# A change to a kernel

A Trainium2 kernel in raw Bass. Each change is traced through the code before it is run; then its result is given, and at the end why.

## The inputs

The reference program's inputs, by name, type and shape:

~~~text
x: float32 [32, 128, 256]
ctx_1024: float32 [32, 128, 256]
mask_BxSxS2_bk1: bool [32, 128, 128]
mask_SxS2_bk0: bool [128, 128]
L0_attn_Wq: float32 [256, 256]
L0_attn_bq: float32 [256]
L0_attn_Wk: float32 [256, 256]
L0_attn_bk: float32 [256]
L0_attn_Wv: float32 [256, 256]
L0_attn_bv: float32 [256]
L0_attn_Wo: float32 [256, 256]
L0_attn_bo: float32 [256]
L0_ffn_w_gate: float32 [704, 256]
L0_ffn_w_up: float32 [704, 256]
L0_ffn_w_down: float32 [256, 704]
L1_attn_ln1_g: float32 [256]
L1_attn_ln1_b: float32 [256]
L1_attn_ln2_g: float32 [256]
L1_attn_ln2_b: float32 [256]
L1_attn_Wqkv: float32 [256, 768]
L1_attn_Wo: float32 [256, 256]
L1_attn_W1: float32 [256, 1024]
L1_attn_b1: float32 [1024]
L1_attn_W2: float32 [1024, 256]
L1_attn_b2: float32 [256]
L1_xattn_wq: float32 [256, 256]
L1_xattn_bq: float32 [256]
L1_xattn_wk: float32 [256, 256]
L1_xattn_bk: float32 [256]
L1_xattn_wv: float32 [256, 256]
L1_xattn_bv: float32 [256]
L1_xattn_wo: float32 [256, 256]
L1_xattn_bo: float32 [256]
L1_ffn_w_gate: float32 [768, 256]
L1_ffn_w_up: float32 [768, 256]
L1_ffn_w_down: float32 [256, 768]
~~~

## The kernel

This version passes the check below. Parts that the changes do not touch are left out, as marked.

~~~python
from contextlib import ExitStack
import numpy as np
import concourse.bass as bass
from concourse import mybir
F32 = mybir.dt.float32
F16 = mybir.dt.float16
BF16 = mybir.dt.bfloat16
U32 = mybir.dt.uint32
U8 = mybir.dt.uint8
ALU = mybir.AluOpType
ACT = mybir.ActivationFunctionType
AX = mybir.AxisListType
P = 128
D = 256
KD = D // P
HEADS = 16
DH = D // HEADS
SLOT = 32
PER = P // SLOT
QUADS = HEADS // PER
GROUP = P // DH
NB = 32
STREAMS = 2
ITER = NB // STREAMS
# ... lines 25 to 27 left out
FG = 1024
FGC = FG // P
F8 = 768
F8C = F8 // P
EPS = 1e-5
Q_SCALE = DH ** -0.5
MASK_ADD = -10000.0
MASK_OUT = -float(2 ** 100)
ROUND = 1.5 * 2 ** 23
ROUND4 = 1.5 * 2 ** 22
TIES_DOWN = 1.0 - 2.0 ** -24
QMAX16 = 32767.0
TINY = 1e-12
ATTENTION = dict(stats=1, scale=1, xn=1, xT_ps=1, xT=1, qk_ps=1, qT=1, kT=1, kbd=1, kbd_hi=1, v=1, s_ps=4, shift=4,
                 prob=4, pT_ps=4, pT=4, o_ps=1, oT=1, otok_ps=1, o=1, onT_ps=1, onT=1, out_ps=1, x_new=1)
COUNTS = {
    "self": dict(ATTENTION, xbias=1),
    "cross": dict(ATTENTION, maskf=1, kbd=0, kbd_hi=0, kT=0, xT_ps=0, xT=0, onT_ps=0, onT=0, out_ps=0),
    "ffn4": dict(stats=1, scale=1, xn=1, xT_ps=1, xT=1, gu_ps=1, act=1, h=1, hT_ps=1, hT=1, out_ps=1, x_new=1),
    "rope": dict(ATTENTION, stats=2, scale=2, kT=0, qkrot=1, qkT_ps=1),
    "gelu": dict(stats=1, scale=1, xn=1, xT_ps=1, xT=1, hT_ps=2, hT=1, out_ps=1, xbias=1, x_new=1),
    "cross2": dict(ATTENTION, xbias=1),
    "q_in": dict(stats=1, scale=1),
    "q_up": dict(xn=1, xT_ps=1, xT=1, gu_ps=1, act=1, mx=1),
    "q_gate": dict(h=1, act=1, mx=1),
    "q_mul": dict(xload=1, gu_ps=1, act=1, mx=1),
    "q_down": dict(h=1, hT_ps=1, hT=1, out_ps=1, x_new=1),
}
ORDER = ["self", "cross", "ffn4", "rope", "gelu", "cross2", "q_in", "q_up", "q_gate", "q_mul", "q_down"]
class Signal:
    def __init__(self, name, sems, stages):
        self.name, self.sems, self.stages = name, sems, stages
    def value(self, stage, i, n):
        before = sum(ITER * COUNTS[s].get(self.name, 0) for s in self.stages[:self.stages.index(stage)])
        return i * COUNTS[stage].get(self.name, 0) + (before + n)
    def total(self, stage):
        return self.value(stage, ITER, 0)
class OwnSteps:
    def __init__(self, engine, sem):
        self.engine, self.sem, self.base, self.n = engine, sem, 0, 0
    def step(self, instruction):
        instruction.then_inc(self.sem, 1)
        self.n += 1
        return self.base + self.n
    def wait(self, value):
        self.engine.wait_ge(self.sem, value)
    def loop(self, i, each, trips=ITER):
        self.start, self.each, self.trips = self.base + self.n, each, trips
        self.base, self.n = i * each + self.start, 0
    def end(self):
        assert self.n == self.each, (self.n, self.each)
        self.base, self.n = self.start + self.trips * self.each, 0
def decoder(nc, w, out, stages=ORDER):
    ctx = ExitStack()
    with ctx:
        def sb(name, shape, dt=F32):
            return ctx.enter_context(nc.sbuf_tensor(name, shape, dt))
        def sem(name):
            return ctx.enter_context(nc.semaphore(name))
# ... lines 87 to 110 left out
        def cut(n):
            v = arena[:, at[0]:at[0] + n]
            at[0] += n
            return v
        S = [dict() for _ in range(STREAMS)]
        for s in range(STREAMS):
# ... lines 117 to 124 left out
            b["oT"], b["on"] = cut(QUADS * P), cut(D)
            b["onT"] = cut(D).rearrange("p (c t) -> p c t", c=KD)
            b["rot_a"], b["rot_b"], b["qk"] = cut(2 * D), cut(2 * D), cut(2 * D)
            b["ctxT"], b["ctx"] = cut(D).rearrange("p (c t) -> p c t", c=KD), cut(D)
# ... lines 129 to 147 left out
        w4d = y_res[:, 11:17, :]
        assert KD * 2 * F4 == 11 * D and F4C == 6
        def attention_weights(r):
            return [r[:, a * KD * D:(a + 1) * KD * D].rearrange("p (k n) -> p k n", k=KD) for a in range(4)]
        att_w = {"self": attention_weights(region[0]), "rope": attention_weights(region[1]),
                 "cross2": attention_weights(region[1])}
        w_qk2 = region[1][:, 0:2 * KD * D].rearrange("p (k n) -> p k n", k=KD)
        w_g1 = region[0][:, 0:2048].rearrange("p (k n) -> p k n", k=KD)
        w_g2 = region[0][:, 2048:4096].rearrange("p (k n) -> p k n", k=FGC)
        banks = [ctx.enter_context(nc.psum_tensor(f"banks{s}", [P, 4, 512], F32)) for s in range(STREAMS)]
# ... lines 158 to 172 left out
        def wait(eng, stage, name, s, i, n):
            eng.wait_ge(sg[name].sems[s], sg[name].value(stage, i, n))
        def raised(name, s, instruction):
            instruction.then_inc(sg[name].sems[s], 1)
        def phases(engine, phase, own=None, each=0):
            phase(0, 0, None, 0, 1)
            with engine.Fori(0, ITER - 2) as i:
                if own:
                    own.loop(i, each, ITER - 2)
                phase(1, i, i, i + 1, i + 1)
                phase(0, i + 1, i, i + 1, i + 2)
                if own:
                    own.end()
            phase(1, ITER - 2, ITER - 2, ITER - 1, ITER - 1)
            phase(0, ITER - 1, ITER - 2, ITER - 1, None)
            phase(1, ITER - 1, ITER - 1, None, None)
        has = lambda st: st in stages
        kinds = [k for k in ("self", "cross", "ffn4", "rope", "gelu", "cross2") if has(k)]
        both = range(STREAMS)
        WQ = [("g4", F4, True), ("u4", F4, True), ("d4", D, True), ("g8", F8, False), ("u8", F8, False), ("d8", D, False)]
# ... lines 193 to 202 left out
        bank = lambda k: banks[k // 4][:, k % 4, :]
# ... lines 204 to 230 left out
        def _(sp):
            for n, (name, nrow, _) in enumerate(WQ):
# ... lines 233 to 241 left out
                if n == 0:
                    sp.dma_start(x_res[:, :, :], w["x"].rearrange("b p d -> p b d")).then_inc(x_in, 16)
            if has("cross"):
                with sp.Fori(0, ITER) as i:
                    for s in both:
                        t = i * 2 + s
                        wait(sp, "cross", "s_ps", s, i, 0)
                        sp.wait_ge(consts, 5)
                        for h in range(GROUP):
# ... lines 251 to 256 left out
            if has("gelu"):
                if has("self"):
                    for s in both:
                        sp.wait_ge(sg["x_new"].sems[s], sg["x_new"].total("self"))
                sp.wait_ge(wa_in, 16 * 4)
                sp.dma_start(w_g1, w["W1"].rearrange("(k p) n -> p k n", p=P)).then_inc(wa_in, 16)
                sp.dma_start(w_g2, w["W2"].rearrange("(k p) n -> p k n", p=P)).then_inc(wa_in, 16)
            if has("cross2"):
                if has("rope"):
                    for s in both:
                        sp.wait_ge(sg["x_new"].sems[s], sg["x_new"].total("rope"))
                for dst, n in zip(att_w["cross2"], ("wq3", "wk3", "wv3", "wo3")):
                    sp.dma_start(dst, w[n].rearrange("(k p) n -> p k n", p=P)).then_inc(wb_in, 16)
                if has("gelu"):
                    for s in both:
                        sp.wait_ge(sg["x_new"].sems[s], sg["x_new"].total("gelu"))
                with sp.Fori(0, ITER) as i:
                    for s in both:
# ... lines 275 to 279 left out
            if has("q_down"):
                with sp.Fori(0, ITER) as i:
                    for s in both:
                        wait(sp, "q_down", "x_new", s, i, 1)
                        sp.dma_start(out[bass.ds(i * 2 + s, 1), :, :].rearrange("b p d -> p (b d)"),
                                     x_res[:, bass.ds(i * 2 + s, 1), :].rearrange("p b d -> p (b d)")).then_inc(stored, 16)
                sp.wait_ge(stored, 16 * NB)
            else:
                for s in both:
                    sp.wait_ge(sg["x_new"].sems[s], sg["x_new"].total(stages[-1]))
                sp.dma_start(out.rearrange("b p d -> p b d"), x_res[:, :, :]).then_inc(stored, 16)
                sp.wait_ge(stored, 16)
        @block.gpsimd
        def _(pool):
# ... lines 294 to 324 left out
            def row_scale(stage, s, i, n):
                wait(pool, stage, "stats", s, i, n)
                t = own.step(g.tensor_tensor(S[s]["ve"][:, :], S[s]["mv"][:, 1:2], eps_col[:, :], ALU.add))
                own.wait(t)
                if stage == "cross":
                    t = own.step(g.tensor_tensor(S[s]["ve"][:, :], S[s]["ve"][:, :], minus_half[:, :], ALU.pow))
                    own.wait(t)
                    raised("scale", s, g.tensor_tensor(S[s]["rstd"][:, :], S[s]["ve"][:, :], quarter[:, :], ALU.mult))
                else:
                    raised("scale", s, g.tensor_tensor(S[s]["rstd"][:, :], S[s]["ve"][:, :], minus_half[:, :], ALU.pow))
            pool.wait_ge(params_in, 16 * n_params)
            for st in stages:
                if st in ("self", "cross", "rope", "cross2"):
                    def next_rows(s, i):
                        for n in range(COUNTS[st]["stats"]):
                            row_scale(st, s, i, n + 1)
                        if st in ("self", "cross2"):
                            wait(pool, st, "xn", s, i, 1)
                            xt = x_res[:, bass.ds(i * 2 + s, 1), :].rearrange("p b d -> p (b d)")
                            raised("xbias", s, g.tensor_tensor(xt, xt, rows["bo0" if st == "self" else "bo3"][:, :], ALU.add))
                    def spread_keys(s, i):
                        if st != "cross":
                            wait(pool, st, "qT" if st == "rope" else "kT", s, i, 1)
                            raised("kbd_hi", s, g.tensor_tensor(S[s]["kbd"][:, 1], S[s]["kT"][:, 1:2, :].to_broadcast([P, GROUP, P]),
                                                                own_head[:, :].unsqueeze(2).to_broadcast([P, GROUP, P]), ALU.mult))
                    def phase(s, i, back, front, ahead):
                        if ahead is not None:
                            next_rows(s, ahead)
                        if front is not None:
                            spread_keys(1 - s, front)
                    for s in both:
                        next_rows(s, 0)
                    spread_keys(0, 0)
                    phases(pool, phase, own, 2 * {"self": 1, "cross": 2, "rope": 2, "cross2": 1}[st])
                elif st == "ffn4":
                    with pool.Fori(0, ITER) as i:
# ... lines 361 to 364 left out
                elif st == "gelu":
                    with pool.Fori(0, ITER) as i:
# ... lines 367 to 369 left out
                        for s in both:
                            wait(pool, st, "xn", s, i, 1)
                            xt, yt = (r[:, bass.ds(i * 2 + s, 1), :].rearrange("p b d -> p (b d)") for r in (x_res, y_res))
                            t = own.step(g.tensor_tensor(yt, yt, rows["b2"][:, :], ALU.add))
                            own.wait(t)
                            raised("xbias", s, g.tensor_tensor(xt, xt, yt, ALU.add))
                        own.end()
                elif st == "q_in":
# ... lines 378 to 394 left out
        def _(act):
            for dst, src in params:
                act.dma_start(dst, src).then_inc(params_in, 16)
            def copy(dst, src):
                return nc.scalar.activation(dst, src, ACT.Copy)
            for dst, n in zip(att_w["self"], ("wq0", "wk0", "wv0", "wo0")):
                act.dma_start(dst, w[n].rearrange("(k p) n -> p k n", p=P)).then_inc(wa_in, 16)
            if has("rope"):
                for dst, n in zip((w_qk2, att_w["rope"][2], att_w["rope"][3]), ("wqk2", "wv2", "wo2")):
                    act.dma_start(dst, w[n].rearrange("(k p) n -> p k n", p=P)).then_inc(wb_in, 16)
                act.dma_start(rot_cos, w["cos"]).then_inc(wb_in, 16)
                act.dma_start(rot_sin, w["sin"]).then_inc(wb_in, 16)
            for st in stages:
                if st in ("self", "cross", "rope", "cross2"):
                    def copy_xT(s, i):
                        if st == "cross":
                            wait(act, st, "qk_ps", s, i, 1)
                            raised("qT", s, copy(S[s]["qT"].rearrange("p c t -> p (c t)"), banks[s][:, 0, 0:D]))
                        else:
                            wait(act, st, "xT_ps", s, i, 1)
                            raised("xT", s, copy(S[s]["xT"].rearrange("p c t -> p (c t)"), banks[s][:, 0, 0:D]))
                    def copy_v(s, i):
                        wait(act, st, "qk_ps", s, i, 1)
                        raised("v", s, copy(S[s]["vaug"][:, :, 0:DH], banks[s][:, 0, D:2 * D].rearrange("p (h e) -> p h e", h=HEADS)))
                    def copy_qkT(s, i):
                        wait(act, st, "qkT_ps", s, i, 1)
                        raised("qT", s, copy(S[s]["qkT"], banks[s][:, 2, :]))
                    def copy_oT(s, i):
                        wait(act, st, "o_ps", s, i, 1)
                        raised("oT", s, copy(S[s]["oT"], banks[s][:, 0, :]))
                    def copy_onT(s, i):
                        if st != "cross":
                            wait(act, st, "onT_ps", s, i, 1)
                            raised("onT", s, copy(S[s]["onT"].rearrange("p c t -> p (c t)"), banks[s][:, 2, 0:D]))
                    def exponential(s, i, c):
                        wait(act, st, "shift", s, i, c + 1)
                        raised("prob", s, nc.scalar.activation(S[s]["prob"][:, c % 2], S[s]["prob"][:, c % 2], ACT.Exp))
                    def copy_pT(s, i, c):
                        wait(act, st, "pT_ps", s, i, c + 1)
                        raised("pT", s, copy(S[s]["pT"][:, c % 2].rearrange("p j t -> p (j t)"), banks[s][:, 1, :]))
                    def phase(s, i, back, front, ahead):
                        o = 1 - s
                        if back is not None:
                            copy_oT(o, back)
                        exponential(s, i, 0)
                        if front is not None:
                            copy_xT(o, front)
                        exponential(s, i, 1)
                        copy_pT(s, i, 0)
                        copy_pT(s, i, 1)
                        if back is not None:
                            copy_onT(o, back)
                        if front is not None and st == "rope":
                            copy_v(o, front)
                        exponential(s, i, 2)
                        copy_pT(s, i, 2)
                        exponential(s, i, 3)
                        copy_pT(s, i, 3)
                        if front is not None and st == "rope":
                            copy_qkT(o, front)
                    copy_xT(0, 0)
                    if st == "rope":
# ... lines 457 to 520 left out
        def _(dve):
            own = OwnSteps(dve, dve_steps)
            v = nc.vector
            def global_scales(number, which):
                own.wait(own.base + own.n)
                n = len(which)
                v.tensor_reduce(gmax[:, 0:n], amax[:, 0:n, :], AX.X, ALU.max).then_inc(g_row, 1)
                dve.wait_ge(g_all, number)
                for k, q in enumerate(which):
                    t = own.step(v.tensor_scalar(qs[:, q, 0:1], gall[:, k:k + 1], 1.0 / QMAX16, TINY, ALU.mult, ALU.max))
                    own.wait(t)
                    v.reciprocal(qs[:, q, 1:2], qs[:, q, 0:1]).then_inc(g_scale, 1)
                dve.wait_ge(g_scale, {1: 1, 2: 3, 3: 4, 4: 5}[number])
            def block_scales(src, nblk, size, amax_t, scale_t, inv_t, levels, ties):
                t = own.step(v.tensor_reduce(amax_t, src.rearrange("p (b e) -> p b e", e=size), AX.X, ALU.max,
                                             apply_absolute_value=True))
                own.wait(t)
                t = own.step(v.tensor_scalar(scale_t, amax_t, 1.0 / levels, TINY, ALU.mult, ALU.max))
                own.wait(t)
                t = own.step(v.reciprocal(inv_t, scale_t))
                own.wait(t)
                t = own.step(v.tensor_scalar(inv_t, inv_t, ties, None, ALU.mult))
                own.wait(t)
            def fp4(src, dst, y, c, scale_t, inv_t, nblk):
# ... lines 545 to 551 left out
                own.wait(t)
                t = own.step(v.tensor_tensor(y, y, c, ALU.add))
                own.wait(t)
                t = own.step(v.tensor_tensor(y, y, c, ALU.subtract))
# ... lines 556 to 558 left out
            for n, (name, nrow, is4) in enumerate(WQ):
# ... lines 560 to 574 left out
                else:
# ... lines 576 to 578 left out
                    own.wait(t)
                    t = own.step(v.tensor_scalar(y, y, ROUND, ROUND, ALU.add, ALU.subtract))
                    own.wait(t)
                    t = own.step(v.tensor_scalar(y, y, 7.0, -8.0, ALU.min, ALU.max))
# ... lines 583 to 599 left out
            def tile(r, i, s):
                return r[:, bass.ds(i * 2 + s, 1), :].rearrange("p b d -> p (b d)")
# ... lines 602 to 618 left out
            for st in stages:
                if st in ("self", "cross", "rope", "cross2"):
# ... lines 621 to 625 left out
                    def statistics(s, src):
                        own.wait(own.step(v.bn_stats(S[s]["bn"][:, :], src)))
                        v.tensor_copy(settled[:, :], S[s]["bn"][:, 0:1])
                        raised("stats", s, v.bn_aggr(S[s]["mv"][:, :], S[s]["bn"][:, :]))
                    def normalise(s, i, n, src, dst):
                        wait(dve, st, "scale", s, i, n)
                        return v.tensor_scalar(dst, src, S[s]["mv"][:, 0:1], S[s]["rstd"][:, 0:1], ALU.subtract, ALU.mult)
                    def norm_a(s, i):
                        statistics(s, tile(x_res, i, s))
                    def norm_b(s, i):
                        if st == "rope":
                            own.wait(own.step(normalise(s, i, 1, tile(x_res, i, s), tile(y_res, i, s))))
                            v.tensor_copy(settled[:, :], minus_half[:, :])
                            statistics(s, tile(y_res, i, s))
                        else:
                            raised("xn", s, normalise(s, i, 1, tile(x_res, i, s), S[s]["xn"]))
                    def norm_c(s, i):
                        if st == "rope":
                            own.wait(own.step(normalise(s, i, 2, tile(y_res, i, s), S[s]["xn"])))
                            own.wait(own.step(v.tensor_tensor(S[s]["xn"], S[s]["xn"], rows["g1"][:, :], ALU.mult)))
                            raised("xn", s, v.tensor_tensor(S[s]["xn"], S[s]["xn"], rows["b1n"][:, :], ALU.add))
                    def take_qkv(s, i):
                        b = S[s]
                        if st in ("self", "cross2"):
                            bq, bk, bv = ("bq0", "bk0", "bv0") if st == "self" else ("bq3", "bk3", "bv3")
                            wait(dve, st, "qk_ps", s, i, 1)
                            raised("kT", s, v.tensor_tensor(b["kT"], halves(banks[s][:, 1, D:2 * D]),
                                                            cols[bk][:, :].unsqueeze(2).to_broadcast([P, KD, P]), ALU.add))
                            raised("qT", s, v.scalar_tensor_tensor(b["qT"], halves(banks[s][:, 1, 0:D]), Q_SCALE,
                                                                   cols[bq][:, :].unsqueeze(2).to_broadcast([P, KD, P]),
                                                                   ALU.mult, ALU.add))
                            raised("v", s, v.tensor_tensor(b["vaug"][:, :, 0:DH], heads(banks[s][:, 0, D:2 * D]),
                                                           heads(rows[bv][:, :]), ALU.add))
                        elif st == "cross":
                            dve.wait_ge(kv_in[s], (i + 1) * (16 * (GROUP + 2)))
                            raised("maskf", s, v.tensor_scalar(b["maskf"][:, :], b["mask_u8"][:, :], MASK_ADD, None, ALU.mult))
                            raised("v", s, v.tensor_copy(b["vaug"][:, :, 0:DH], heads(b["ctx"])))
                        else:
                            wait(dve, st, "qk_ps", s, i, 1)
                            own.step(v.tensor_tensor(b["rot_a"], banks[s][:, 1, :], rot_cos, ALU.mult))
                            pairs = banks[s][:, 1, :].rearrange("p (n two) -> p n two", two=2)
                            turned = b["rot_b"].rearrange("p (n two) -> p n two", two=2)
                            own.step(v.scalar_tensor_tensor(turned[:, :, 0], pairs[:, :, 1], -1.0, rot_sin, ALU.mult, ALU.mult))
                            own.wait(own.step(v.tensor_tensor(turned[:, :, 1], pairs[:, :, 0], rot_sin, ALU.mult)))
                            raised("qkrot", s, v.tensor_tensor(b["qk"], b["rot_a"], b["rot_b"], ALU.add))
                    def spread_keys(s, i):
                        if st != "cross":
                            wait(dve, st, "qT" if st == "rope" else "kT", s, i, 1)
                            raised("kbd", s, v.tensor_tensor(S[s]["kbd"][:, 0], S[s]["kT"][:, 0:1, :].to_broadcast([P, GROUP, P]),
                                                             own_head[:, :].unsqueeze(2).to_broadcast([P, GROUP, P]), ALU.mult))
                    def row_max(s, i, c):
                        wait(dve, st, "s_ps", s, i, c + 1)
                        row_sums[c] = own.step(v.tensor_reduce(S[s]["rmax"][:, c * PER:(c + 1) * PER],
                                                               banks[s][:, 2 + c % 2, :].rearrange("p (j t) -> p j t", j=PER), AX.X, ALU.max))
                    def shift(s, i, c):
                        own.wait(row_sums[c])
                        if c >= 2:
                            wait(dve, st, "pT_ps", s, i, c - 1)
                        raised("shift", s, v.tensor_tensor(
                            S[s]["prob"][:, c % 2], banks[s][:, 2 + c % 2, :].rearrange("p (j t) -> p j t", j=PER),
                            S[s]["rmax"][:, c * PER:(c + 1) * PER].unsqueeze(2).to_broadcast([P, PER, P]), ALU.subtract))
                    def weigh(s, i):
                        wait(dve, st, "otok_ps", s, i, 1)
                        o = banks[s][:, 1, :].rearrange("p (h e) -> p h e", h=HEADS)
                        own.wait(own.step(v.reciprocal(S[s]["rden"][:, :], o[:, :, DH])))
                        raised("o", s, v.tensor_tensor(heads(S[s]["on"]), o[:, :, 0:DH],
                                                       S[s]["rden"][:, :].unsqueeze(2).to_broadcast([P, HEADS, DH]), ALU.mult))
                    def residual(s, i):
                        r = tile(y_res if st == "rope" else x_res, i, s)
                        if st == "cross":
                            wait(dve, st, "o", s, i, 1)
                            raised("x_new", s, v.tensor_tensor(r, r, S[s]["on"], ALU.add))
                            return
                        wait(dve, st, "out_ps", s, i, 1)
                        if st != "rope":
                            wait(dve, st, "xbias", s, i, 1)
                        raised("x_new", s, v.tensor_tensor(r, r, banks[s][:, 3, 0:D], ALU.add))
                    def phase(s, i, back, front, ahead):
                        o = 1 - s
                        row_max(s, i, 0)
                        shift(s, i, 0)
                        row_max(s, i, 1)
                        shift(s, i, 1)
                        if back is not None:
                            weigh(o, back)
                        if ahead is not None:
                            norm_a(s, ahead)
                        row_max(s, i, 2)
                        shift(s, i, 2)
                        if ahead is not None:
                            norm_b(s, ahead)
                        if front is not None and st == "rope":
                            take_qkv(o, front)
                        row_max(s, i, 3)
                        shift(s, i, 3)
                        if front is not None and st != "rope":
                            take_qkv(o, front)
                        if back is not None:
                            residual(o, back)
                        if front is not None:
                            spread_keys(o, front)
                        if ahead is not None:
                            norm_c(s, ahead)
                    for s in both:
                        norm_a(s, 0)
                        norm_b(s, 0)
                        norm_c(s, 0)
                    take_qkv(0, 0)
                    spread_keys(0, 0)
                    phases(dve, phase, own, {"self": 12, "cross": 12, "rope": 26, "cross2": 12}[st])
                    weigh(1, ITER - 1)
                    residual(1, ITER - 1)
                elif st == "ffn4":
                    with dve.Fori(0, ITER) as i:
                        own.loop(i, 2 + 2 * (10 + 10))
                        xs = lambda s: tile(x_res, i, s)
                        ts = [own.step(v.bn_stats(S[s]["bn"][:, :], xs(s))) for s in both]
                        own.wait(ts[1])
                        v.tensor_copy(settled[:, :], S[1]["bn"][:, 0:1])
                        for s in both:
                            raised("stats", s, v.bn_aggr(S[s]["mv"][:, :], S[s]["bn"][:, :]))
                        for s in both:
                            b = S[s]
                            wait(dve, st, "scale", s, i, 1)
                            wait(dve, st, "stats", s, i, 1)
                            t = own.step(v.tensor_scalar(b["xn"], xs(s), b["mv"][:, 0:1], b["rstd"][:, 0:1], ALU.subtract, ALU.mult))
                            own.wait(t)
                            nb = D // 16
                            block_scales(b["xn"], nb, 16, b["bmax"][:, 0:nb], b["bscale"][:, 0:nb], b["binv"][:, 0:nb], 6.0, TIES_DOWN)
                            raised("xn", s, fp4(b["xn"], b["xq"], b["q_y"][:, 0:D], b["q_c"][:, 0:D],
                                                b["bscale"][:, 0:nb], b["binv"][:, 0:nb], nb))
                        for s in both:
                            b = S[s]
                            wait(dve, st, "gu_ps", s, i, 1)
                            wait(dve, st, "act", s, i, 1)
                            halves = b["hid"].rearrange("p (b f) -> p b f", b=2)
                            t = own.step(v.tensor_tensor(halves, halves, banks[s][:, 2:4, 0:F4 // 2], ALU.mult))
                            own.wait(t)
                            nb = F4 // 16
                            block_scales(b["hid"], nb, 16, b["bmax"][:, 0:nb], b["bscale"][:, 0:nb], b["binv"][:, 0:nb], 6.0, TIES_DOWN)
                            raised("h", s, fp4(b["hid"], b["hq"], b["q_y"], b["q_c"], b["bscale"][:, 0:nb], b["binv"][:, 0:nb], nb))
                        for s in both:
                            wait(dve, st, "out_ps", s, i, 1)
                            raised("x_new", s, v.tensor_tensor(xs(s), xs(s), banks[s][:, 2, 0:D], ALU.add))
                        own.end()
                elif st == "gelu":
                    with dve.Fori(0, ITER) as i:
                        own.loop(i, 6)
                        ts = norm(st, i, 1, lambda s: tile(y_res, i, s), lambda s: S[s]["xn"], None)
                        for s in both:
                            own.wait(ts[s])
                            ts[s] = own.step(v.tensor_tensor(S[s]["xn"], S[s]["xn"], rows["g2"][:, :], ALU.mult))
                        for s in both:
                            own.wait(ts[s])
                            raised("xn", s, v.tensor_tensor(S[s]["xn"], S[s]["xn"], rows["b2n"][:, :], ALU.add))
                        for s in both:
                            wait(dve, st, "out_ps", s, i, 1)
                            wait(dve, st, "xbias", s, i, 1)
                            xt = tile(x_res, i, s)
                            raised("x_new", s, v.tensor_tensor(xt, xt, banks[s][:, 3, 0:D], ALU.add))
                        own.end()
                elif st == "q_in":
# ... lines 788 to 796 left out
                elif st == "q_up":
                    with dve.Fori(0, ITER) as i:
                        own.loop(i, 4)
                        ts = []
                        for s in both:
                            wait(dve, st, "xT_ps", s, i, 0)
                            ts.append(own.step(v.tensor_scalar(S[s]["q8x"], tile(y_res, i, s), qs[:, 0, 1:2], ROUND, ALU.mult, ALU.add)))
                        for s in both:
                            own.wait(ts[s])
# ... lines 806 to 817 left out
                elif st == "q_gate":
                    with dve.Fori(0, ITER) as i:
# ... lines 820 to 822 left out
                        for s in both:
                            ts.append(own.step(v.tensor_scalar(S[s]["q8a"], gt(s), qs[:, 1, 1:2], ROUND, ALU.mult, ALU.add)))
                        for s in both:
                            own.wait(ts[s])
                            raised("h", s, v.tensor_scalar(S[s]["q8a"], S[s]["q8a"], ROUND, qs[:, 1, 0:1], ALU.subtract, ALU.mult))
                        for s in both:
                            wait(dve, st, "act", s, i, 1)
                            ts[s] = own.step(v.tensor_scalar(S[s]["q8b"], S[s]["q8b"], 65536.0, ROUND, ALU.mult, ALU.add))
                        for s in both:
                            own.wait(ts[s])
# ... lines 833 to 843 left out
                elif st == "q_mul":
                    with dve.Fori(0, ITER) as i:
# ... lines 846 to 848 left out
                        for s in both:
                            ts.append(own.step(v.tensor_scalar(S[s]["q8b"], gt(s), qs[:, 3, 1:2], ROUND, ALU.mult, ALU.add)))
                        for s in both:
                            own.wait(ts[s])
# ... lines 853 to 866 left out
                elif st == "q_down":
                    with dve.Fori(0, ITER) as i:
# ... lines 869 to 871 left out
                        for s in both:
                            ts.append(own.step(v.tensor_scalar(S[s]["q8a"], gt(s), qs[:, 4, 1:2], ROUND, ALU.mult, ALU.add)))
                        for s in both:
                            own.wait(ts[s])
                            raised("h", s, v.tensor_scalar(S[s]["q8a"], S[s]["q8a"], ROUND, qs[:, 4, 0:1], ALU.subtract, ALU.mult))
                        for s in both:
                            wait(dve, st, "out_ps", s, i, 1)
                            xt = tile(x_res, i, s)
                            raised("x_new", s, v.tensor_tensor(xt, xt, banks[s][:, 2, 0:D], ALU.add))
                        own.end()
        @block.tensor
        def _(pe):
            mm, tr = nc.tensor.matmul, nc.tensor.transpose
            pe.wait_ge(consts, 1)
            for n in range(len(WQ)):
# ... lines 887 to 897 left out
            for st in stages:
                if st in ("self", "cross", "rope", "cross2"):
                    mask_w, idm = {"self": (None, None), "cross": (None, ident_h), "rope": (causal, ident_b),
                                   "cross2": (mask2, ident_b)}[st]
                    if st == "rope":
# ... lines 903 to 905 left out
                    def transpose_x(s, i):
                        wait(pe, st, "xn", s, i, 1)
                        for k in range(KD):
                            last = tr(banks[s][:, 0, k * P:(k + 1) * P], S[s]["xn"][:, k * P:(k + 1) * P], ident[:, :])
                        raised("qk_ps" if st == "cross" else "xT_ps", s, last)
                    def project(s, i):
                        if st == "cross":
                            return
                        b, ps = S[s], banks[s]
                        wait(pe, st, "xT", s, i, 1)
                        src = b["xT"]
                        if st == "cross2":
                            pe.wait_ge(kv_in[s], (i + 1) * 16 + (16 * (GROUP + 2) * ITER if has("cross") else 0))
                            src = b["ctxT"]
                        if st == "rope":
                            for k in range(KD):
                                mm(ps[:, 1, :], b["xT"][:, k, :], w_qk2[:, k, :], start=k == 0, stop=k == KD - 1)
                        else:
                            for a, rows_t, wt in ((0, b["xT"], att_w[st][0]), (1, src, att_w[st][1])):
                                for c in range(KD):
                                    for k in range(KD):
                                        mm(ps[:, 1, a * D + c * P:a * D + (c + 1) * P], wt[:, k, c * P:(c + 1) * P], rows_t[:, k, :],
                                           start=k == 0, stop=k == KD - 1)
                        for k in range(KD):
                            last = mm(ps[:, 0, D:2 * D], src[:, k, :], att_w[st][2][:, k, :], start=k == 0, stop=k == KD - 1)
                        raised("qk_ps", s, last)
                    def transpose_qk(s, i):
                        if st == "rope":
                            wait(pe, st, "qkrot", s, i, 1)
                            for c in range(2 * KD):
                                last = tr(banks[s][:, 2, c * P:(c + 1) * P], S[s]["qk"][:, c * P:(c + 1) * P], ident[:, :])
                            raised("qkT_ps", s, last)
                    def scores(s, i, c):
                        b, ps = S[s], banks[s]
                        if c == 0:
                            wait(pe, st, "qT", s, i, 1)
                            if st == "cross":
                                pe.wait_ge(kv_in[s], (i + 1) * (16 * (GROUP + 2)))
                                wait(pe, st, "maskf", s, i, 1)
                            else:
                                wait(pe, st, "kbd", s, i, 1)
                            wait(pe, st, "v", s, i, 1)
                        if c >= 2:
                            wait(pe, st, "shift", s, i, c - 1)
                            if c == 2 and st != "cross":
                                wait(pe, st, "kbd_hi", s, i, 1)
                        masked = st != "self"
                        half = slice(c % 2 * PER, (c % 2 + 1) * PER)
                        last = mm(ps[:, 2 + c % 2, :], b["qT"][:, c // 2, :], b["kbd"][:, c // 2, half, :].rearrange("p j t -> p (j t)"),
                                  start=True, stop=not masked)
                        if masked:
                            m = b["maskf"] if st == "cross" else mask_w
                            last = mm(ps[:, 2 + c % 2, :], idm[:, :], m[:, :].unsqueeze(1).to_broadcast([P, PER, P]),
                                      start=False, stop=True)
                        raised("s_ps", s, last)
                    def transpose_prob(s, i, c):
                        if c:
                            wait(pe, st, "pT", s, i, c)
                        wait(pe, st, "prob", s, i, c + 1)
                        for j in range(PER):
                            last = tr(banks[s][:, 1, j * P:(j + 1) * P], S[s]["prob"][:, c % 2, j, :], ident[:, :])
                        raised("pT_ps", s, last)
                    def weighted(s, i, c):
                        b, ps = S[s], banks[s]
                        wait(pe, st, "pT", s, i, c + 1)
                        for j in range(PER):
                            last = mm(ps[SLOT * j:SLOT * (j + 1), 0, c * P:(c + 1) * P], b["vaug"][:, c * PER + j, :],
                                      b["pT"][:, c % 2, j, :], start=True, stop=True)
                        if c == QUADS - 1:
                            raised("o_ps", s, last)
                    def transpose_o(s, i):
                        wait(pe, st, "oT", s, i, 1)
                        for c in range(QUADS):
                            last = tr(banks[s][:, 1, c * P:(c + 1) * P], S[s]["oT"][:, c * P:(c + 1) * P], ident[:, :])
                        raised("otok_ps", s, last)
                    def transpose_on(s, i):
                        if st != "cross":
                            wait(pe, st, "o", s, i, 1)
                            for k in range(KD):
                                last = tr(banks[s][:, 2, k * P:(k + 1) * P], S[s]["on"][:, k * P:(k + 1) * P], ident[:, :])
                            raised("onT_ps", s, last)
                    def output(s, i):
                        if st != "cross":
                            wait(pe, st, "onT", s, i, 1)
                            for k in range(KD):
                                last = mm(banks[s][:, 3, 0:D], S[s]["onT"][:, k, :], att_w[st][3][:, k, :], start=k == 0, stop=k == KD - 1)
                            raised("out_ps", s, last)
                    def phase(s, i, back, front, ahead):
                        o = 1 - s
                        scores(s, i, 1)
                        if back is not None:
                            transpose_o(o, back)
                        if front is not None:
                            transpose_x(o, front)
                        transpose_prob(s, i, 0)
                        scores(s, i, 2)
                        if back is not None:
                            transpose_on(o, back)
                        if front is not None and st == "rope":
                            project(o, front)
                        transpose_prob(s, i, 1)
                        weighted(s, i, 0)
                        scores(s, i, 3)
                        if front is not None and st != "rope":
                            project(o, front)
                        transpose_prob(s, i, 2)
                        weighted(s, i, 1)
                        if back is not None:
                            output(o, back)
                        transpose_prob(s, i, 3)
                        weighted(s, i, 2)
                        if front is not None:
                            transpose_qk(o, front)
                            scores(o, front, 0)
                        weighted(s, i, 3)
                    transpose_x(0, 0)
                    project(0, 0)
                    transpose_qk(0, 0)
                    scores(0, 0, 0)
                    phases(pe, phase)
                    transpose_o(1, ITER - 1)
                    transpose_on(1, ITER - 1)
                    output(1, ITER - 1)
                elif st == "ffn4":
                    with pe.Fori(0, ITER) as i:
                        for s in both:
                            b, ps = S[s], banks[s]
                            wait(pe, st, "xn", s, i, 1)
                            for k in range(KD):
                                last = tr(ps[:, 0, k * P:(k + 1) * P], b["xq"][:, k * P:(k + 1) * P], ident[:, :])
                            raised("xT_ps", s, last)
                        for s in both:
                            b, ps = S[s], banks[s]
                            wait(pe, st, "xT", s, i, 1)
                            for a in range(4):
                                for k in range(KD):
                                    last = mm(ps[:, a, 0:F4 // 2], b["xT"][:, k, :], w4[:, k, a * (F4 // 2):(a + 1) * (F4 // 2)],
                                              start=k == 0, stop=k == KD - 1)
                            raised("gu_ps", s, last)
                        for s in both:
                            b, ps = S[s], banks[s]
                            wait(pe, st, "h", s, i, 1)
                            for c in range(F4C):
                                n = min(P, F4 - c * P)
                                last = tr(ps[0:n, c // 4, c % 4 * P:(c % 4 + 1) * P], b["hq"][:, c * P:c * P + n], ident[:, :])
                            raised("hT_ps", s, last)
                        for s in both:
                            b, ps = S[s], banks[s]
                            wait(pe, st, "hT", s, i, 1)
                            for c in range(F4C):
                                n = min(P, F4 - c * P)
                                last = mm(ps[:, 2, 0:D], b["hT"][0:n, c, :], w4d[0:n, c, :], start=c == 0, stop=c == F4C - 1)
                            raised("out_ps", s, last)
                elif st == "gelu":
                    pe.wait_ge(wa_in, 16 * 6)
                    with pe.Fori(0, ITER) as i:
                        for s in both:
                            b, ps = S[s], banks[s]
                            wait(pe, st, "xn", s, i, 1)
                            for k in range(KD):
                                last = tr(ps[:, 0, k * P:(k + 1) * P], b["xn"][:, k * P:(k + 1) * P], ident[:, :])
                            raised("xT_ps", s, last)
                        for s in both:
                            b, ps = S[s], banks[s]
                            wait(pe, st, "xT", s, i, 1)
                            for c in range(FGC):
                                for k in range(KD):
                                    last = mm(ps[:, 1 + c // 4, c % 4 * P:(c % 4 + 1) * P], w_g1[:, k, c * P:(c + 1) * P], b["xT"][:, k, :],
                                              start=k == 0, stop=k == KD - 1)
                                if c % 4 == 3:
                                    raised("hT_ps", s, last)
                        for s in both:
                            b, ps = S[s], banks[s]
                            wait(pe, st, "hT", s, i, 1)
                            for c in range(FGC):
                                last = mm(ps[:, 3, 0:D], b["hT"][:, c, :], w_g2[:, c, :], start=c == 0, stop=c == FGC - 1)
                            raised("out_ps", s, last)
                elif st == "q_up":
                    with pe.Fori(0, ITER) as i:
                        for s in both:
# ... lines 1086 to 1090 left out
                        for s in both:
                            b, ps = S[s], banks[s]
                            wait(pe, st, "xT", s, i, 1)
                            for a in range(3):
                                for k in range(KD):
                                    last = mm(ps[:, 1 + a, :], b["q8xT"][:, k, :], w8[:, k, a * 512:(a + 1) * 512],
                                              start=k == 0, stop=k == KD - 1)
                            raised("gu_ps", s, last)
                elif st == "q_mul":
                    with pe.Fori(0, ITER) as i:
                        for s in both:
# ... lines 1102 to 1104 left out
                            for a, n in ((0, 512), (1, 256)):
                                for k in range(KD):
                                    last = mm(ps[:, 1 + a, 0:n], b["q8xT"][:, k, :], w8[:, k, F8 + a * 512:F8 + a * 512 + n],
                                              start=k == 0, stop=k == KD - 1)
                            raised("gu_ps", s, last)
                elif st == "q_down":
                    with pe.Fori(0, ITER) as i:
# ... lines 1112 to 1117 left out
                        for s in both:
                            b, ps = S[s], banks[s]
                            wait(pe, st, "hT", s, i, 1)
                            for c in range(F8C):
                                last = mm(ps[:, 2, 0:D], b["q8b"][:, c * P:(c + 1) * P], w8d[:, c, :], start=c == 0, stop=c == F8C - 1)
                            raised("out_ps", s, last)
def kernel(**inputs):
# ... lines 1125 to 1149 left out
    w = {k: nc.dram_tensor(f"in_{k}", v.shape, mybir.dt.from_np(v.dtype), kind="ExternalInput").ap() for k, v in data.items()}
    out = nc.dram_tensor("out", (NB, P, D), F32, kind="ExternalOutput").ap()
# ... lines 1152 to 1155 left out
~~~

## The check

Each version is built for the chip and then run in the instruction-level simulator with its race detector on. The run must end, and the outputs must be finite and agree with the reference within bounds. A version can fail by a data race, a semaphore race, a deadlock, NaN or inf, wrong values, a read of memory that it has not written, or a refusal by the build. The simulator fills memory that was never written with NaN and refuses most reads of bytes that still belong to an earlier tile.

## Change 1, to the kernel above

~~~diff
--- before.py
+++ after.py
@@ -699,7 +699,7 @@
                         wait(dve, st, "out_ps", s, i, 1)
                         if st != "rope":
                             wait(dve, st, "xbias", s, i, 1)
-                        raised("x_new", s, v.tensor_tensor(r, r, banks[s][:, 3, 0:D], ALU.add))
+                        raised("x_new", s, v.tensor_tensor(r, r, banks[s][:, 0, 0:D], ALU.add))
                     def phase(s, i, back, front, ahead):
                         o = 1 - s
                         row_max(s, i, 0)
@@ -720,10 +720,10 @@
                         shift(s, i, 3)
                         if front is not None and st != "rope":
                             take_qkv(o, front)
+                        if front is not None:
+                            spread_keys(o, front)
                         if back is not None:
                             residual(o, back)
-                        if front is not None:
-                            spread_keys(o, front)
                         if ahead is not None:
                             norm_c(s, ahead)
                     for s in both:
@@ -988,11 +988,12 @@
                         if st != "cross":
                             wait(pe, st, "onT", s, i, 1)
                             for k in range(KD):
-                                last = mm(banks[s][:, 3, 0:D], S[s]["onT"][:, k, :], att_w[st][3][:, k, :], start=k == 0, stop=k == KD - 1)
+                                last = mm(banks[s][:, 0, 0:D], S[s]["onT"][:, k, :], att_w[st][3][:, k, :], start=k == 0, stop=k == KD - 1)
                             raised("out_ps", s, last)
                     def phase(s, i, back, front, ahead):
                         o = 1 - s
-                        scores(s, i, 1)
+                        if st != "cross":
+                            scores(s, i, 1)
                         if back is not None:
                             transpose_o(o, back)
                         if front is not None:
@@ -1001,27 +1002,33 @@
                         scores(s, i, 2)
                         if back is not None:
                             transpose_on(o, back)
+                        transpose_prob(s, i, 1)
+                        weighted(s, i, 0)
+                        if back is not None and st == "rope":
+                            output(o, back)
                         if front is not None and st == "rope":
                             project(o, front)
-                        transpose_prob(s, i, 1)
-                        weighted(s, i, 0)
                         scores(s, i, 3)
+                        if back is not None and st != "rope":
+                            output(o, back)
                         if front is not None and st != "rope":
                             project(o, front)
                         transpose_prob(s, i, 2)
                         weighted(s, i, 1)
-                        if back is not None:
-                            output(o, back)
                         transpose_prob(s, i, 3)
                         weighted(s, i, 2)
                         if front is not None:
                             transpose_qk(o, front)
                             scores(o, front, 0)
+                            if st == "cross":
+                                scores(o, front, 1)
                         weighted(s, i, 3)
                     transpose_x(0, 0)
                     project(0, 0)
                     transpose_qk(0, 0)
                     scores(0, 0, 0)
+                    if st == "cross":
+                        scores(0, 0, 1)
                     phases(pe, phase)
                     transpose_o(1, ITER - 1)
                     transpose_on(1, ITER - 1)
~~~

### Trace

1. The diff, hunk by hunk.
   - `residual`: the PSUM read moves from `banks[s][:, 3, 0:D]` to `banks[s][:, 0, 0:D]`.
   - DVE `phase`: `spread_keys(o, front)` now precedes `residual(o, back)`.
   - `output`: the matmul target moves from bank 3 to bank 0, columns 0:256; `out_ps` is kept.
   - PE `phase`: `scores(s, i, 1)` is skipped at the start for cross. `output(o, back)` moves up, before `project` (rope: before `scores` 3; others: after it). Rope's `project` moves behind `transpose_prob` 1 and `weighted` 0.
   - PE phase tail and prologue: cross issues `scores(o, front, 1)` right after `scores(o, front, 0)`, and `scores(0, 0, 1)` before `phases`.

2. Who uses bank 0 of stream o during a phase? In PE order: `transpose_o` waits `oT`, so ACT's `copy_oT` has read the old sums. `transpose_x(o, front)` fills 0:256. `output(o, back)` fills 0:256 again. `project` fills 256:512. Readers are ACT `copy_xT`, ACT `copy_v` (rope), DVE `take_qkv` (self, cross2) and now DVE `residual`. `weighted` in this phase writes stream s, a separate PSUM tensor.

3. Can `output` overwrite the transposed x before `copy_xT` has read it? `output` waits only `onT`, not `xT`. ACT's order is `copy_oT`, exponential 0, `copy_xT(o, front)`, exponential 1, `copy_pT` 0, `copy_pT` 1, `copy_onT(o, back)`. The Trainium skill gives ScalarE's queue as strict FIFO, so the `onT` increment on completion of `copy_onT` stands behind the earlier `copy_xT`. The xT words are in SBUF before bank 0 is rewritten.

4. Accumulation bits: could one `start=True` clear another open group in bank 0? The `output` pair (k=0, k=1) is closed before `project` opens its v group, and both run on PE in program order. The transposes do not accumulate. The clear of the whole bank by the v group's first matmul touches bits, not the output data, as the Trainium skill states for `first_mm`.

5. Does PE write bank 0 of o (v half) while DVE reads the out half? In self and cross2, DVE runs `take_qkv(o, front)` first, with `wait(dve, st, "qk_ps", s, i, 1)`; `qk_ps` is raised by the last v matmul. In rope, `take_qkv` comes even earlier, with the same wait. `residual` therefore starts after `project` has ended. In cross `project` returns and `residual` reads only `on`.

6. ACT against DVE in rope: `copy_v(o, front)` reads bank 0, 256:512, and the Trainium skill counts two engines reading one bank and quadrant as a collision. DVE's `spread_keys(o, front)` now precedes `residual` and waits `qT` in rope. `qT` is raised by `copy_qkT`, which ACT runs after `copy_v`. That line orders the two reads; it only works because of the swap.

7. The swap removes an old order: `kbd` used to imply that `residual` was done, which protected bank 3 from `scores(o, front, 1)`. The out data has left bank 3, so that need is gone. The new need is bank 0: the next write to it for stream o is `weighted(o, front, 0)` in the next phase. It waits `pT` 1, from `copy_pT`, from `transpose_prob` 0, from `prob` 1, from `shift(o, front, 0)`. That shift stands after `residual` on DVE, so the chain holds.

8. First trips: `phase(0, 0, None, 0, 1)` has o=1, no output and no residual; `project(1, 0)` proceeds as usual. In the middle, `phase(1, i, i, i+1, i+1)` outputs stream 0 trip i, then projects stream 0 trip i+1. At the end, `phase(1, 15, 15, None, None)` outputs stream 0 trip 15 with no front, so nothing else touches its bank 0. Then `output(1, 15)` and `residual(1, 15)` follow. The next stage's bank 0 transpose waits on its `xn`, raised by DVE behind these residuals.

9. Deadlock in rope? PE needs `onT` at `output`; ACT reaches `copy_onT` after `copy_pT` 1, fed by `transpose_prob` 1, which PE now issues before. `onT_ps` was raised earlier still. Then `project` raises `qk_ps` for `copy_v` and `take_qkv`; `scores` 3 waits `shift` 2, already behind DVE's `weigh`. DVE's `row_max` 3 follows `take_qkv`, and PE's `scores` 3 follows `project`: same direction. `spread_keys` waits `qT`, fed by `transpose_qk` from `qkrot`; none of this needs `x_new`. No cycle.

10. Deadlock in self and cross2? `scores` 3 comes before `output` and needs `shift` 2 only. `output` needs `onT`, which follows `pT` 1. `take_qkv` waits `qk_ps`, `residual` waits `out_ps` (earlier on PE) and `xbias` from an older trip. It closes.

11. Does `kbd` get overwritten early now that `residual`'s `out_ps` wait comes later? `take_qkv` stands before `spread_keys` and has waited `qk_ps(front)`, which PE raises after the previous trip's scores of that stream.

12. Bank 2 reuse: `transpose_on` writes it, `copy_onT` reads it, `transpose_qk` or `scores(o, front, 0)` rewrites it. `output`, with its `onT` wait, still lies between them.

13. Bank 1 in rope: `project` rewrites the region that `weigh` reads; `transpose_on` waited `o` before it. Moving `project` later only adds distance.

14. Cross: does `scores(o, front, 1)` overwrite bank 3 while `shift(o, front-1, 3)` reads it? The preceding `scores(o, front, 0)` waits `maskf` and `v`, raised in `take_qkv(o, front)`, a phase after that shift on DVE. It also waits `kv_in` and `qT`, covering key rows and queries for c=1, since `c // 2` is 0 and `half` is 4:8 of the loaded block.

15. Cross counts: prologue gives stream 0 trip 0 scores 0 and 1, and `phase(0, 0, ...)` gives 2 and 3. Stream 1 trip 15 gets 0 and 1 in `phase(0, 15, 14, 15, None)`, whose front is 15, then 2 and 3 in the last phase. Four `s_ps` per trip remain in order, so `row_max`'s c+1 and SP's `wait(sp, "cross", "s_ps", s, i, 0)` keep their meaning. The next key load still follows score 3 of the trip before.

16. Weight regions: SP reloads region 0 and 1 after `x_new` totals of self and rope. The last `residual` waits the last `output`, and every `project` precedes that on PE. `onT` itself is rewritten by ACT only after the next `onT_ps`, behind `output` on PE. Operands stay legal: PE writes fp32 PSUM, 256 columns in one bank, and DVE reads one PSUM input.

17. Forecast: no fault found. The riskiest new access is `residual` reading bank 0 beside rope's `copy_v`; `wait(dve, st, "qT" if st == "rope" else "kT", s, i, 1)`, now ahead of it, closes that. Next is `output` over xT, closed by ACT's FIFO before `onT`. The arena layout and ACT epilogue are partly left out, but the changed lines add no new SBUF buffer. The version should pass.

Verdict before the run: it passes the check (chance of passing: 88 in 100).

### Result

The version passed the check.

## Why change 1 passed

A near version failed with a data race:

~~~text
PsumBankConflict: PSUM bank conflict (core 0): PE WRITE(banks0) and the earlier DVE READ(banks0) both use PSUM bank 3, partitions 0-31, and nothing orders them: the earlier instruction is DVE instruction #131 and engine PE is only synchronized with DVE instructions through #130.
Prior Instruction I-1925 : DVE TensorTensor out=[dt.float32@x_res_set:R[DVE_tmp_1932][[8192, 128], [1, 256]]] in=[dt.float32@x_res_set:R[DVE_tmp_1932][[8192, 128], [1, 256]], dt.float32@banks0_set+1536:[[2048, 128], [1, 256]]] op=AluOpType.add  update:S[x_new_a]++1
[cut]
~~~

From that version to this one:

~~~diff
--- before.py
+++ after.py
@@ -700,5 +700,5 @@
                         if st != "rope":
                             wait(dve, st, "xbias", s, i, 1)
-                        raised("x_new", s, v.tensor_tensor(r, r, banks[s][:, 3, 0:D], ALU.add))
+                        raised("x_new", s, v.tensor_tensor(r, r, banks[s][:, 0, 0:D], ALU.add))
                     def phase(s, i, back, front, ahead):
                         o = 1 - s
@@ -989,5 +989,5 @@
                             wait(pe, st, "onT", s, i, 1)
                             for k in range(KD):
-                                last = mm(banks[s][:, 3, 0:D], S[s]["onT"][:, k, :], att_w[st][3][:, k, :], start=k == 0, stop=k == KD - 1)
+                                last = mm(banks[s][:, 0, 0:D], S[s]["onT"][:, k, :], att_w[st][3][:, k, :], start=k == 0, stop=k == KD - 1)
                             raised("out_ps", s, last)
                     def phase(s, i, back, front, ahead):
@@ -1003,14 +1003,16 @@
                         if back is not None:
                             transpose_on(o, back)
+                        transpose_prob(s, i, 1)
+                        weighted(s, i, 0)
+                        if back is not None and st == "rope":
+                            output(o, back)
                         if front is not None and st == "rope":
                             project(o, front)
-                        transpose_prob(s, i, 1)
-                        weighted(s, i, 0)
                         scores(s, i, 3)
+                        if back is not None and st != "rope":
+                            output(o, back)
                         if front is not None and st != "rope":
                             project(o, front)
                         transpose_prob(s, i, 2)
-                        if back is not None:
-                            output(o, back)
                         weighted(s, i, 1)
                         transpose_prob(s, i, 3)
~~~

The easiest break is the order lost by the DVE swap. In the kernel before the change `residual` preceded `spread_keys`, so `scores(o, front, 0)`, by waiting `kbd`, also waited for the DVE read of the output bank. After the swap, `kbd` no longer covers that read.

The near version still put the output in bank 3. Its run names DVE #131, an add into x_res reading `banks0_set+1536` (bank 3) and raising `x_new_a`: `residual` for stream 0. PE was synchronized only through #130, likely `spread_keys`. The printed part of the message does not name the PE write; it is likely `scores(s, i, 1)`, the next write of that bank, which waits for no later DVE step.

Moving `output` and `residual` to bank 0 removes that pair. Bank 0's next PE write for the stream is `weighted` 0, behind `pT`, `prob` and `shift`, and that shift follows `residual` on DVE. Within the phase, `output` stands before `project`. `residual` follows `take_qkv`'s `qk_ps` wait, and in rope also `spread_keys`' `qT` wait, which puts it after ACT's `copy_v`.

The rule comes from the message and the PSUM page: two engines on one bank and quadrant need an order, whatever the columns.

On a chip. No chip run of this version is shown, and a pass in the simulator leaves that open.

The trace in hindsight. The forecast was right. Step 7 decided it: it found the lost order behind `kbd`, the bank 3 danger from `scores(o, front, 1)`, and the chain that guards bank 0. The near run matches its bank 3 half. Step 17 ranked `copy_v` as the riskiest neighbour; no run without that order is shown.

Step 9 is false in "`scores` 3 waits `shift` 2, already behind DVE's `weigh`". For c = 3 the wait value is c - 1 = 2, met by `shift(s, i, 1)`, which stands ahead of `weigh`. The absence of a cycle still holds.

The pass settles the doubts about deadlock and cross counts for the simulator only. The left-out ACT epilogue was noted in step 17 and not guessed at.

To carry over. When a consumer's read is moved behind another raise on the same engine, check which later writers of its PSUM bank relied on that raise, and find the wait that now orders the bank's next write.
